# A change to a kernel

A Trainium2 kernel in raw Bass. Each change is traced through the code before it is run; then its result is given, and at the end why.

## The inputs

The reference program's inputs, by name, type and shape:

~~~text
x: float32 [32, 128, 128]
ctx_1024: float32 [32, 128, 128]
g_xattn: float32 [2]
g_ffn: float32 [2]
L0_xattn_w_sim: float32 [384]
L0_xattn_b_sim: float32 [1]
L0_xattn_W_qv: float32 [512, 128]
L0_xattn_b_qv: float32 [128]
L0_ffn_gate_weight: float32 [64, 128]
L0_ffn_e_bias: float32 [64]
L0_ffn_w1: float32 [64, 64, 128]
L0_ffn_w2: float32 [64, 128, 64]
L0_ffn_w3: float32 [64, 64, 128]
L0_ffn_shared_gate: float32 [128, 128]
L0_ffn_shared_up: float32 [128, 128]
L0_ffn_shared_down: float32 [128, 128]
L1_xattn_Wq: float32 [128, 128]
L1_xattn_bq: float32 [128]
L1_xattn_Wk: float32 [128, 128]
L1_xattn_bk: float32 [128]
L1_xattn_Wv: float32 [128, 128]
L1_xattn_bv: float32 [128]
L1_xattn_Wo: float32 [128, 128]
L1_xattn_bo: float32 [128]
L1_ffn_router_w: float32 [8, 128]
L1_ffn_router_bias: float32 [8]
L1_ffn_sw1: float32 [128, 256]
L1_ffn_sw3: float32 [128, 256]
L1_ffn_sw2: float32 [256, 128]
L1_ffn_ew1: float32 [8, 128, 128]
L1_ffn_ew2: float32 [8, 128, 128]
~~~

## The kernel

This version passes the check below. Parts that the changes do not touch are left out, as marked.

~~~python
from contextlib import ExitStack
import concourse.bass as bass
from concourse import mybir
F32 = mybir.dt.float32
BF16 = mybir.dt.bfloat16
I32 = mybir.dt.int32
ALU = mybir.AluOpType
ACT = mybir.ActivationFunctionType
AX = mybir.AxisListType
P = 128
NT = 32
QT = 4
NQ = NT // QT
E0 = 64
# ... lines 15 to 18 left out
E1 = 8
HEADS = 16
HD = P // HEADS
# ... lines 22 to 29 left out
def after(eng, sem, t, per=1):
# ... lines 31 to 35 left out
def pipeline(eng, count, ring, stages):
    last = max(lag for lag, _ in stages)
    first = -(-(last + ring) // ring) * ring
    turns = (count - first) // ring
    def one(s):
        for lag, step in stages:
            t = s - lag
            if 0 <= t < count:
                step(t, t % ring, t // ring)
    for s in range(first):
        one(s)
    with eng.Fori(0, turns) as i:
        for v in range(ring):
            for lag, step in stages:
                c = first + v - lag
                step(i * ring + c, c % ring, i + c // ring)
    for s in range(first + turns * ring, count + last):
        one(s)
def build(nc, A, out, dbg=None):
    ctx = ExitStack()
    with ctx:
# ... lines 57 to 59 left out
        def sem(name):
            if name not in sems:
                sems[name] = ctx.enter_context(nc.semaphore(name))
            return sems[name]
        bank = [ctx.enter_context(nc.psum_tensor(f"bank{k}", [P, 512], F32)) for k in range(8)]
        rows_dram = nc.dram_tensor("token_rows", (NT * P, ROW), F32).ap()
        acc_dram = [nc.dram_tensor(f"expert_sums{j}", (NROWS, P), F32).ap() for j in range(2)]
        x_all = sb("x_all", NT * P)
        xT_all = sb("xT_all", NT * P)
# ... lines 69 to 72 left out
        ones_bf = sb("ones_bf", P, BF16)
        tri_bf = sb("tri_bf", P, BF16)
        ipart = sb("ipart", 1, I32)
        pcol = sb("pcol", 1)
        dump_row = sb("dump_row", 1)
        tile_no = sb("tile_no", NT)
        itile = sb("itile", NT, I32)
        iota_a = sb("iota_a", 16 * E0, BF16)
        iota_b = sb("iota_b", 8 * E0, BF16)
        mod8 = sb("mod8", 8)
        imod8 = sb("imod8", 8, I32)
        same8 = sb("same8", P)
        head_m = sb("head_m", 4)
        ihead = sb("ihead", 4, I32)
        group_m = sb("group_m", 4)
        vmask = sb("vmask", 4 * P)
# ... lines 89 to 91 left out
        rowv = sb("rowv", 512)
        BQV, EB, BO, RB, BSIM, GX, GF, BV = 0, 128, 192, 320, 328, 329, 331, 333
        th = sb("th", 4)
# ... lines 95 to 100 left out
        wnat = sb("wnat", 8 * P)
        wT = sb("wT", 8 * P)
        GATE, SG, SU, SD, WQ, WK, WV, WO = range(8)
        rw_nat = sb("rw_nat", P)
        rwT = sb("rwT", P)
        bqv_row = sb("bqv_row", P)
        bo_row = sb("bo_row", P)
        bv_rep = sb("bv_rep", P)
        sw1 = sb("sw1", 256)
        sw3 = sb("sw3", 256)
        sw2 = sb("sw2", 256)
        ew1 = sb("ew1", E1 * P)
        ew2 = sb("ew2", E1 * P)
# ... lines 114 to 121 left out
        RA = 4
# ... lines 123 to 247 left out
        fh = [carve(512) for _ in range(2)]
        fg = [carve(512) for _ in range(2)]
        eh = [carve(512) for _ in range(2)]
# ... lines 251 to 257 left out
        IDENT_OK, ZEROS_OK, ROWV_OK, WCOL_OK, CONSTS_OK = 2, 5, 6, 8, 31
        BQV_OK, WQV_OK, BO_OK, WO_OK, SD_OK, HEAD_OK, SW_OK = 1, 2, 3, 4, 5, 6, 8
        @block.sync
        def _(sp):
# ... lines 262 to 275 left out
            sp.dma_start(wn[0:E0, GATE, :], A["L0_ffn_gate_weight"]).then_inc(sem("wnat_in"), 16)
            for name, k in (("L0_ffn_shared_gate", SG), ("L0_ffn_shared_up", SU), ("L0_ffn_shared_down", SD),
                            ("L1_xattn_Wq", WQ), ("L1_xattn_Wk", WK), ("L1_xattn_Wv", WV), ("L1_xattn_Wo", WO)):
                sp.dma_start(wn[:, k, :], A[name]).then_inc(sem("wnat_in"), 16)
            sp.dma_start(rw_nat[0:E1, :], A["L1_ffn_router_w"]).then_inc(sem("wnat_in"), 16)
            sp.dma_start(xv[:, 8:NT, :], xd[:, 8:NT, :]).then_inc(sem("x_rest"), 16)
# ... lines 282 to 290 left out
            sp.wait_ge(sem("pool_setup"), ZEROS_OK)
# ... lines 292 to 295 left out
            sp.dma_start(sw1[:, :], A["L1_ffn_sw1"]).then_inc(sem("w_late"), 16)
            sp.dma_start(sw3[:, :], A["L1_ffn_sw3"]).then_inc(sem("w_late"), 16)
# ... lines 298 to 327 left out
            with sp.Fori(0, NQ) as q:
                sp.wait_ge(sem("y_added"), 1 + ((q * E1 + E1) * QT))
# ... lines 330 to 332 left out
            sp.wait_ge(sem("out_done"), 16 * NQ)
            if dbg:
                for k, v in dbg.items():
                    sp.dma_start(v, {"x_all": x_all, "kT_all": kT_all, "v_all": v_all, "slot_tok": slot_tok, "cnt": cnt,
                                     "bo_row": bo_row}[k][:, :]).then_inc(sem("dbg"), 16)
                sp.wait_ge(sem("dbg"), 16 * len(dbg))
        @block.gpsimd
        def _(pool):
            k = [0]
            def link(ins):
                k[0] += 1
                ins.then_inc(sem("pool_setup"), 1)
                pool.wait_ge(sem("pool_setup"), k[0])
            start(pool, "pool")
            link(pool.memset(ident[:, :], 0.0))
            link(pool.affine_select(out=ident[:, :], in_=ident[:, :], compare_op=ALU.not_equal, fill=1.0, base=0,
                               pattern=[[-1, P]], channel_multiplier=1))
            assert k[0] == IDENT_OK
# ... lines 351 to 353 left out
            assert k[0] == ZEROS_OK
            pool.wait_ge(sem("rows_in"), 16 * 7)
            link(pool.partition_broadcast(rowv[:, 0:BV], rowin[0:1, 0:BV]))
            assert k[0] == ROWV_OK
            pool.wait_ge(sem("cols_in"), 16 * 4)
# ... lines 359 to 397 stand in the diff
            def a_gmax(t, u, r):
                pool.wait_ge(sem("max_steps"), t * 3 + 2)
                hold(pool, sem("pool_passed"))
                pool.partition_all_reduce(gmax[u], msim[u], P, bass.bass_isa.ReduceOp.max).then_inc(sem("gmax_done"), 1)
            def a_bias(t, u, r):
                after(pool, sem("x1_done"), t - RA)
                if isinstance(t, int) and t == 0:
                    pool.wait_ge(sem("scaled"), BQV_OK)
                pool.tensor_tensor(xb[u], x_all[:, at(t)], bqv_row[:, :], ALU.add).then_inc(sem("xb_done"), 1)
            def a_pow1(t, u, r):
                after(pool, sem("ve1_done"), t, 3)
                pool.tensor_tensor(rstd1[u], ve1[u], half_pow[:, 0:1], ALU.pow).then_inc(sem("rstd1_done"), 1)
# ... lines 410 to 417 stand in the diff
            pool.wait_ge(sem("xn1T_psum"), NT)
            pool.wait_ge(sem("out_psum"), NT)
            for u in range(2):
                pool.memset(w2T[u], 0.0).then_inc(sem("w2T_zero"), 1)
            pool.memset(s_bf[:, 0:E0], 0.0).then_inc(sem("s_done"), 1)
            def sh_product(q):
                pool.wait_ge(sem("shu_done"), 1 + (q + 1))
                if not isinstance(q, int):
                    pool.wait_ge(sem("shy_psum"), q)
                pool.tensor_tensor(sh_h, sh_s, sh_u, ALU.mult).then_inc(sem("shh_done"), 1)
            def sh_add(q):
                pool.wait_ge(sem("shy_done"), 1 + (q + 1))
                xq = x_all[:, (NQ - 1) * 512:] if isinstance(q, int) else x_all[:, bass.ds(q * 512, 512)]
                pool.tensor_tensor(xq, xq, sh_y, ALU.add).then_inc(sem("shx_done"), 1)
            def running_sums(q):
                pool.wait_ge(sem("m_done"), q + 1)
                for j in range(QT):
                    c = q * (QT * E0) + j * E0
                    pool.wait_ge(sem("s_done"), q * QT + (j + 1))
                    sc_ = (lambda a: slice(a, a + E0)) if isinstance(q, int) else (lambda a: bass.ds(a, E0))
                    pool.tensor_tensor(s_bf[:, sc_(c + E0)], s_bf[:, sc_(c)], m_bf[:, sc_(c)], ALU.add
                                       ).then_inc(sem("s_done"), 1)
            sh_product(0)
            with pool.Fori(0, NQ - 1) as q:
# ... lines 442 to 468 left out
            def c_sum(t, u, r):
                after(pool, sem(f"sums_in{u % 2}"), r * 2 + u // 2, 32)
                after(pool, sem("x2_done"), t - 2)
                pool.tensor_tensor(x2[u], a0[u], a1[u], ALU.add).then_inc(sem("x2a"), 1)
                after(pool, sem("x2a"), t)
                pool.tensor_tensor(x_all[:, at(t)], x2[u], x_all[:, at(t)], ALU.add).then_inc(sem("x2_done"), 1)
# ... lines 475 to 490 left out
            def c_v(t, u, r):
                after(pool, sem("pv_psum"), t - 2)
                pool.tensor_tensor(vbd[u].rearrange("p (h k) -> p h k", h=4),
                                   v_all[:, at(t)].rearrange("p (a k) -> p a k", a=1).broadcast_to([P, 4, P]),
                                   vmask[:, :].rearrange("p (h k) -> p h k", h=4),
                                   ALU.mult).then_inc(sem("vbd_done"), 1)
            def c_row(t, u, r):
                after(pool, sem("srec_done"), t)
                after(pool, sem("rec_psum"), t - 2)
                pool.tensor_tensor(srow[u].rearrange("p (h d) -> p h d", d=HD),
                                   srec[u].rearrange("p (h a) -> p h a", a=1).broadcast_to([P, HEADS, HD]),
                                   ones[:, :].rearrange("p (h d) -> p h d", d=HD), ALU.mult).then_inc(sem("srow_done"), 1)
            def c_bias(t, u, r):
                after(pool, sem("x3_done"), t - 2)
                pool.tensor_tensor(x2b[u], x_all[:, at(t)], bo_row[:, :], ALU.add).then_inc(sem("x2b_done"), 1)
# ... lines 506 to 508 left out
            pipeline(pool, NT, RC, [(4, c_row), (0, c_sum), (1, c_k), (0, c_pow), (3, c_v), (5, d_pow), (1, c_qm),
                                    (4, c_bias)])
        @block.tensor
        def _(pe):
            def T(dst_, src, n=P):
                return pe.transpose(dst_, src, ident[0:n, 0:n])
            start(pe, "pe")
            pe.wait_ge(sem("pool_setup"), IDENT_OK)
            pe.wait_ge(sem("wnat_in"), 16 * 9)
            for k in range(8):
                n = E0 if k == GATE else P
                m = T(bank[k // 4][:, (k % 4) * P:(k % 4) * P + n], wnat[0:n, k * P:(k + 1) * P], n)
                if k % 4 == 3:
                    m.then_inc(sem("wT_psum"), 1)
            T(bank[2][:, 0:E1], rw_nat[0:E1, :], E1).then_inc(sem("wT_psum"), 1)
            pe.wait_ge(sem("wT_done"), 4)
            pe.wait_ge(sem("pool_setup"), WCOL_OK)
            pe.matmul(bank[3][:, 0:P], bv_rep[:, :], wT[:, WO * P:(WO + 1) * P], start=True, stop=True
                      ).then_inc(sem("bvo_psum"), 1)
            pe.wait_ge(sem("pool_setup"), WCOL_OK)
            pe.wait_ge(sem("scaled"), BO_OK)
            pe.wait_ge(sem("scaled"), WQV_OK)
            def a_T(t, u, r):
                after(pe, sem("xn_done"), t)
                after(pe, sem(f"ctx_in{u}"), r, 16)
                after(pe, sem("eT_done"), t - 1, 2)
                b = bank[0]
                T(b[:, 0:P], xn[u])
                T(b[:, P:2 * P], ctx_in[u]).then_inc(sem("T_psum"), 1)
            def a_S(t, u, r):
# ... lines 539 to 544 left out
            def a_PT(t, u, r):
                after(pe, sem("prn_done"), t)
                after(pe, sem("pT_done"), t - 1)
                T(bank[2][:, 0:P], prn[u]).then_inc(sem("pT_psum"), 1)
            def a_HC(t, u, r):
# ... lines 550 to 554 left out
            def a_HQ(t, u, r):
                after(pe, sem("pT_done"), t)
                after(pe, sem("hq_done"), t - 1)
                pe.matmul(bank[3][:, 0:P], ctx_in[u], pT[u], start=True, stop=True).then_inc(sem("hqT_done"), 1)
            def a_OUT(t, u, r):
# ... lines 560 to 562 left out
                after(pe, sem("hq_done"), t)
# ... lines 564 to 568 left out
            def a_XT(t, u, r):
                after(pe, sem("xn1_done"), t)
                after(pe, sem("lg_done"), t - 1)
                T(bank[6][:, 0:P], xn1[u]).then_inc(sem("xn1T_psum"), 1)
            def a_LG(t, u, r):
                after(pe, sem("xn1T_done"), t)
                pe.matmul(bank[6][:, P:2 * P], xn1T[u], wT[:, GATE * P:(GATE + 1) * P], start=True, stop=True
                          ).then_inc(sem("lg_psum"), 1)
            def a_KV(t, u, r):
                after(pe, sem("v_done"), t - 1)
                b = bank[7]
                pe.matmul(b[:, 0:P], wT[:, WK * P:(WK + 1) * P], cT[u], start=True, stop=True)
                pe.matmul(b[:, P:2 * P], cT[u], wT[:, WV * P:(WV + 1) * P], start=True, stop=True
                          ).then_inc(sem("kv_psum"), 1)
            pipeline(pe, NT, RA, [(2, a_S), (4, a_OUT), (3, a_PT), (1, a_T), (5, a_XT), (3, a_HC), (3, a_HQ),
                                  (2, a_KV), (5, a_LG)])
            pe.wait_ge(sem("xT_kept"), NT)
            pe.wait_ge(sem("eT_done"), 2 * NT)
            pe.wait_ge(sem("pr_done"), NT)
            pe.wait_ge(sem("pT_done"), NT)
            pe.wait_ge(sem("scaled"), SD_OK)
            def sh_up(q):
                xq = xT_all[:, 0:512] if isinstance(q, int) else xT_all[:, bass.ds(q * 512, 512)]
                pe.wait_ge(sem("shu_done"), 1 + q)
                pe.matmul(bank[0][:, :], wT[:, SG * P:(SG + 1) * P], xq, start=True, stop=True)
                pe.matmul(bank[1][:, :], wT[:, SU * P:(SU + 1) * P], xq, start=True, stop=True
                          ).then_inc(sem("sh_psum"), 1)
            def sh_down(q):
                pe.wait_ge(sem("shh_done"), 1 + (q + 1))
                pe.wait_ge(sem("shy_done"), 1 + q)
                for j in range(QT):
                    m = pe.matmul(bank[2][:, j * P:(j + 1) * P], sh_h[:, j * P:(j + 1) * P],
                                  wT[:, SD * P:(SD + 1) * P], start=True, stop=True)
                m.then_inc(sem("shy_psum"), 1)
            sh_up(0)
            with pe.Fori(0, NQ - 1) as q:
                sh_up(q + 1)
                sh_down(q)
            sh_down(NQ - 1)
            pe.wait_ge(sem("pool_setup"), CONSTS_OK)
# ... lines 609 to 611 left out
            pe.wait_ge(sem("pool_setup"), ZEROS_OK)
# ... lines 613 to 643 left out
            pe.wait_ge(sem("key_done"), 1 + (NQ))
# ... lines 645 to 647 left out
            pe.wait_ge(sem("hq_done"), NT)
            pe.matmul(bank[3][:, :], same8[:, :], tbl[2][:, :], start=True, stop=True).then_inc(sem("slot_psum"), 1)
            pe.wait_ge(sem("shy_done"), 1 + NQ)
            pe.wait_ge(sem("slot_done"), 1)
            def b_W(t, u, r):
# ... lines 653 to 655 left out
                T(bank[0][:, P:2 * P], w3n[u]).then_inc(sem("w13T_psum"), 1)
                after(pe, sem("w2T_done"), t - 1, 2)
                T(bank[1][:, 0:P], w2n[u]).then_inc(sem("w2T_psum"), 1)
            def b_X(t, u, r):
# ... lines 660 to 662 left out
                T(bank[2][:, P:2 * P], xe[u][:, ROW:ROW + P]).then_inc(sem("xeT_psum"), 1)
# ... lines 664 to 671 left out
            def b_HT(t, u, r):
                after(pe, sem("hh_done"), t)
                after(pe, sem("hhT_done"), t - 1)
                T(bank[4][:, 0:P], hh[u]).then_inc(sem("hhT_psum"), 1)
# ... lines 676 to 683 left out
            def c_XT(t, u, r):
                after(pe, sem("cxn_done"), t)
                after(pe, sem("dlog_done"), t - 6)
                T(bank[0][:, 0:P], cxn[u]).then_inc(sem("cxT_psum"), 1)
# ... lines 688 to 691 left out
            def d_T(t, u, r):
                after(pe, sem("dxn_done"), t)
                after(pe, sem("dlog_done"), t - 1)
                after(pe, sem("q_done"), min(t + 5, NT - 1) if isinstance(t, int) else t + 5)
                T(bank[0][:, 2 * P:3 * P], dxn[u]).then_inc(sem("dxT_psum"), 1)
# ... lines 697 to 733 left out
            def c_RT(t, u, r):
                after(pe, sem("srow_done"), t)
                T(bank[7][:, P:2 * P], srow[u]).then_inc(sem("rec_psum"), 1)
            def c_OUT(t, u, r):
                after(pe, sem("oT_done"), t)
                pe.matmul(bank[7][:, 2 * P:3 * P], oT[u], wT[:, WO * P:(WO + 1) * P], start=True, stop=True
                          ).then_inc(sem("c_out_psum"), 1)
            pe.wait_ge(sem("scaled"), WO_OK)
            of = lambda step, g: lambda t, u, r: step(t, u, g)
            pipeline(pe, NT, RC, [
# ... lines 744 to 749 left out
            pe.wait_ge(sem("ppT_even"), 2 * NT)
            pe.wait_ge(sem("ppT_odd"), 2 * NT)
            pe.wait_ge(sem("x3_done"), NT)
# ... lines 753 to 798 stand in the diff
            act.wait_ge(sem("pool_setup"), ROWV_OK)
            act.activation(th[:, :], rowv[:, GX:GX + 4], ACT.Tanh).then_inc(sem("th_done"), 1)
            act.wait_ge(sem("wT_zero"), 1)
            act.wait_ge(sem("wT_psum"), 3)
            act.activation(wT[:, 0:E0], bank[0][:, 0:E0], ACT.Copy).then_inc(sem("wT_done"), 1)
            act.activation(wT[:, P:4 * P], bank[0][:, P:4 * P], ACT.Copy).then_inc(sem("wT_done"), 1)
            act.activation(wT[:, 4 * P:8 * P], bank[1][:, :], ACT.Copy).then_inc(sem("wT_done"), 1)
            act.activation(rwT[:, 0:E1], bank[2][:, 0:E1], ACT.Copy).then_inc(sem("wT_done"), 1)
            def a_E(t, u, r):
                after(act, sem("T_psum"), t)
                after(act, sem("out_psum"), t - RA)
                after(act, sem("kv_psum"), t - RA)
                act.activation(cT[u], bank[0][:, P:2 * P], ACT.Copy).then_inc(sem("eT_done"), 1)
                act.activation(eT[u], bank[0][:, 0:P], ACT.Copy).then_inc(sem("eT_done"), 1)
            def a_exp(t, u, r):
# ... lines 814 to 817 left out
            def a_eb(t, u, r):
# ... lines 819 to 821 left out
            def a_prn(t, u, r):
                after(act, sem("rs_done"), t)
                after(act, sem("pT_psum"), t - RA)
                act.activation(prn[u], pr[u], ACT.Copy, scale=rs[u]).then_inc(sem("prn_done"), 1)
            def a_pT(t, u, r):
                after(act, sem("pT_psum"), t)
                after(act, sem("hqT_done"), t - RA)
                act.activation(pT[u], bank[2][:, 0:P], ACT.Copy).then_inc(sem("pT_done"), 1)
            def a_hq(t, u, r):
                after(act, sem("hqT_done"), t)
                after(act, sem("out_psum"), t - RA)
                act.activation(hq[u], bank[3][:, 0:P], ACT.Copy).then_inc(sem("hq_done"), 1)
            def a_x1T(t, u, r):
# ... lines 835 to 837 left out
                act.activation(xn1T[u], bank[6][:, 0:P], ACT.Copy).then_inc(sem("xn1T_done"), 1)
            def a_lg(t, u, r):
                after(act, sem("lg_psum"), t)
                act.activation(logits[:, at(t, E0)], bank[6][:, P:P + E0], ACT.Copy).then_inc(sem("lg_done"), 1)
            def a_kv(t, u, r):
                after(act, sem("kv_psum"), t)
                act.activation(kT_all[:, at(t)], bank[7][:, 0:P], ACT.Identity, bias=bk[:, 0:1])
                act.activation(v_all[:, at(t)], bank[7][:, P:2 * P], ACT.Copy).then_inc(sem("v_done"), 1)
            act.wait_ge(sem("cols_in"), 16 * 4)
            pipeline(act, NT, RA, [(3, a_eb), (2, a_exp), (3, a_pT), (1, a_E), (5, a_x1T), (3, a_hq), (2, a_prn),
                                   (2, a_kv), (5, a_lg)])
            act.wait_ge(sem("lg_done"), NT)
            act.activation(sc, logits, ACT.Sigmoid).then_inc(sem("sc_done"), 1)
            for u in range(RA):
                act.wait_ge(sem(f"rows_out{u}"), 16 * (NT // RA))
            def sh_halves(q):
# ... lines 854 to 856 left out
                act.activation(sh_u, bank[1][:, :], ACT.Copy).then_inc(sem("shu_done"), 1)
            def sh_out(q):
                act.wait_ge(sem("shy_psum"), q + 1)
                act.wait_ge(sem("shx_done"), 1 + q)
                act.activation(sh_y, bank[2][:, :], ACT.Copy).then_inc(sem("shy_done"), 1)
            sh_halves(0)
            with act.Fori(0, NQ - 1) as q:
                sh_halves(q + 1)
                sh_out(q)
            sh_out(NQ - 1)
            hv = hot_v.rearrange("p (j v x) -> p j v x", j=QT, v=2)
            hbx = hot_b.rearrange("p (j x) -> p j x", j=QT)
            act.wait_ge(sem("pool_setup"), CONSTS_OK)
            with act.Fori(0, NQ) as q:
# ... lines 871 to 882 left out
            def b_xeT(t, u, r):
                after(act, sem("xeT_psum"), t)
                after(act, sem("h_psum"), t - 2)
                act.activation(xeT[u], bank[2][:, 0:2 * P], ACT.Copy).then_inc(sem("xeT_done"), 1)
# ... lines 887 to 892 left out
            def b_hhT(t, u, r):
                after(act, sem("hhT_psum"), t)
                after(act, sem("y_psum"), t - 2)
                act.activation(hhT[u], bank[4][:, 0:P], ACT.Copy).then_inc(sem("hhT_done"), 1)
            pipeline(act, NPAIR, RB_, [(1, b_w13), (2, b_xeT), (3, b_hhT), (2, b_silu)])
            def c_xT(t, u, r):
                after(act, sem("cxT_psum"), t)
                after(act, sem("q_psum"), t - 2)
                act.activation(cxT[u], bank[0][:, 0:P], ACT.Copy).then_inc(sem("cxT_done"), 1)
# ... lines 902 to 905 left out
            def c_exp(t, u, g):
# ... lines 907 to 909 left out
                for h in range(4):
                    c = g * 4 + h
                    m = act.activation(pexp[g][:, h * P:(h + 1) * P], bank[S_BANK[g]][:, h * P:(h + 1) * P], ACT.Exp,
                                       bias=nmax[u][:, c:c + 1], scale=float(HD) ** -0.5, accum_out=ssum_[u][:, c:c + 1])
                m.then_inc(sem("pexp_done"), 1)
            def c_ppT(t, u, g):
                act.wait_ge(sem("ppT_psum"), t * 4 + (g + 1))
                after(act, sem("pv_psum"), t - 2)
                act.activation(ppT[u][:, g * 512:(g + 1) * 512], bank[4][:, :], ACT.Copy).then_inc(sem("ppT_even"), 1)
            def d_t(t, u, r):
# ... lines 920 to 922 left out
                act.activation(dxT[u], bank[0][:, 2 * P:3 * P], ACT.Copy).then_inc(sem("dxT_done"), 1)
            def d_l(t, u, r):
                after(act, sem("dlog_psum"), t)
                act.activation(dlog[:, at(t, E1)], bank[0][:, 3 * P:3 * P + E1], ACT.Copy).then_inc(sem("dlog_done"), 1)
            of = lambda step, g: lambda t, u, r: step(t, u, g)
            pipeline(act, NT, RC, [
                (3, of(c_exp, 0)), (7, d_l), (3, of(c_exp, 1)), (1, c_xT), (3, of(c_ppT, 0)), (3, of(c_exp, 2)),
                (1, c_q), (3, of(c_exp, 3)), (6, d_t), (3, of(c_ppT, 2)),
            ])
            act.wait_ge(sem("dlog_done"), NT)
            act.activation(dsc, dlog, ACT.Sigmoid).then_inc(sem("dsc_done"), 1)
            with act.Fori(0, NQ) as q:
                for c in range(2):
                    act.wait_ge(sem("f_psum"), q * 2 + (c + 1))
                    act.wait_ge(sem("fh_done"), 1 + (q * 2 + c))
                    act.activation(fg[c], bank[2 - 2 * c][:, :], ACT.Silu).then_inc(sem("fg_done"), 1)
                for e in range(E1):
                    act.wait_ge(sem("eh_psum"), q * E1 + (e + 1))
                    act.wait_ge(sem("ey_psum"), 1 + (q * E1 + (e - 1) if e >= 1 else q * E1))
                    act.activation(eh[e % 2], bank[5 + e % 2][:, :], ACT.Gelu).then_inc(sem("eh_done"), 1)
        @block.vector
        def _(dve):
            k = [0]
            def link(ins):
                k[0] += 1
                ins.then_inc(sem("dve_setup"), 1)
                dve.wait_ge(sem("dve_setup"), k[0])
            start(dve, "dve")
            dve.memset(rwT[:, :], 0.0)
            dve.memset(wT[:, 0:P], 0.0).then_inc(sem("wT_zero"), 1)
            dve.wait_ge(sem("th_done"), 1)
            dve.tensor_scalar(bqv_row[:, :], rowv[:, BQV:BQV + P], th[:, 0:1], None, ALU.mult
                              ).then_inc(sem("scaled"), 1)
            dve.wait_ge(sem("wqv_in"), 16)
            dve.tensor_scalar(wqv[:, :], wqv[:, :], th[:, 0:1], None, ALU.mult).then_inc(sem("scaled"), 1)
            dve.wait_ge(sem("bvo_psum"), 1)
            link(dve.tensor_tensor(bo_row[:, :], bank[3][:, 0:P], rowv[:, BO:BO + P], ALU.add))
            dve.tensor_scalar(bo_row[:, :], bo_row[:, :], th[:, 1:2], None, ALU.mult).then_inc(sem("scaled"), 1)
            dve.tensor_scalar(wT[:, WO * P:(WO + 1) * P], wT[:, WO * P:(WO + 1) * P], th[:, 1:2], None, ALU.mult
# ... lines 962 to 972 stand in the diff
                        first(t, u, r)
                    hold(dve, sem("dve_passed"))
                    dve.bn_stats(s_[u], src[:, at(t)]).then_inc(sem(stats), 1)
# ... lines 976 to 979 left out
                def variance(t, u, r):
                    dve.wait_ge(sem(stats), t * 3 + 2)
                    dve.tensor_scalar(v_[u], m_[u][:, 1:2], EPS, None, ALU.add).then_inc(sem(stats), 1)
                return sums, moments, variance
            def x_there(t, u, r):
                if isinstance(t, int) and t in (0, 8):
                    dve.wait_ge(sem("x_first" if t == 0 else "x_rest"), 16)
            a_sums, a_moments, a_var = norm_steps(x_all, st, mv, ve, "ve_done", x_there)
            def a_xn(t, u, r):
                after(dve, sem("rstd_done"), t)
                after(dve, sem("hc_psum"), t - RA)
                dve.tensor_scalar(xn[u], x_all[:, at(t)], mv[u][:, 0:1], rstd[u], ALU.subtract, ALU.mult
                                  ).then_inc(sem("xn_done"), 1)
            def a_cw(t, u, r):
                dve.wait_ge(sem("eT_done"), t * 2 + 1)
                after(dve, sem("sim_psum"), t - RA)
                dve.tensor_scalar(cw[u], cT[u], wcol[:, 2:3], wcol[:, 0:1], ALU.mult, ALU.add
# ... lines 997 to 1000 left out
            def a_msim(t, u, r):
                dve.wait_ge(sem("max_steps"), t * 3 + 1)
                dve.tensor_scalar(msim[u], mraw[u], rowv[:, BSIM:BSIM + 1], None, ALU.add).then_inc(sem("max_steps"), 1)
            def a_nb(t, u, r):
                dve.wait_ge(sem("max_steps"), t * 3 + 2)
                dve.tensor_scalar(nb[u], msim[u], -1.0, rowv[:, BSIM:BSIM + 1], ALU.mult, ALU.add
# ... lines 1007 to 1023 left out
            def a_eh(t, u, r):
                after(dve, sem("hq_done"), t)
                dve.tensor_tensor(ehT[u], eT[u], hq[u], ALU.mult).then_inc(sem("ehT_done"), 1)
            def a_x1(t, u, r):
                after(dve, sem("out_psum"), t)
                after(dve, sem("xb_done"), t)
                dve.tensor_tensor(x_all[:, at(t)], bank[5][:, 0:P], xb[u], ALU.add).then_inc(sem("x1_done"), 1)
# ... lines 1031 to 1037 left out
                dve.tensor_scalar(xn1[u], x_all[:, at(t)], mv1[u][:, 0:1], rstd1[u], ALU.subtract, ALU.mult
                                  ).then_inc(sem("xn1_done"), 1)
            pipeline(dve, NT, RA, [
# ... lines 1041 to 1046 stand in the diff
            link(dve.tensor_tensor(v3(sfc, E0), v3(sc, E0), eb_b, ALU.add))
            s8v = sfc.rearrange("p (n k) -> p n k", k=8)
            h1, l1 = (b.rearrange("p (n k) -> p n k", k=4) for b in (t1, t2))
# ... lines 1050 to 1074 left out
            with dve.Fori(0, NQ) as q:
                base = q * 9
                n = [0]
                def step(ins):
                    n[0] += 1
                    ins.then_inc(sem("route_steps"), 1)
                    dve.wait_ge(sem("route_steps"), base + n[0])
# ... lines 1082 to 1108 left out
            dve.wait_ge(sem("m_done"), NQ)
# ... lines 1110 to 1117 left out
            with dve.Fori(0, NQ) as q:
                base = q * 4 + 9 * NQ
                n = [0]
                def step(ins):
                    n[0] += 1
                    ins.then_inc(sem("route_steps"), 1)
                    dve.wait_ge(sem("route_steps"), base + n[0])
# ... lines 1125 to 1157 left out
            dve.tensor_copy(filled[:, 0:1], mod8[:, 0:1]).then_inc(sem("tbl_done"), 1)
# ... lines 1159 to 1203 left out
            dve.wait_ge(sem("scaled"), HEAD_OK)
# ... lines 1205 to 1236 left out
            def c_x3(t, u, r):
                after(dve, sem("c_out_psum"), t)
                after(dve, sem("x2b_done"), t)
                dve.tensor_tensor(x_all[:, at(t)], bank[7][:, 2 * P:3 * P], x2b[u], ALU.add).then_inc(sem("x3_done"), 1)
# ... lines 1241 to 1248 left out
            def d_keep(t, u, r):
                after(dve, sem("dxT_done"), t)
                dve.tensor_copy(xT_all[:, at(t)], dxT[u]).then_inc(sem("xT2_kept"), 1)
# ... lines 1252 to 1259 left out
            dve.tensor_scalar(sw2[:, :], sw2[:, :], th[:, 3:4], None, ALU.mult).then_inc(sem("scaled"), 1)
            dve.tensor_scalar(ew2[:, :], ew2[:, :], th[:, 3:4], None, ALU.mult).then_inc(sem("scaled"), 1)
# ... lines 1262 to 1287 left out
            with dve.Fori(0, NQ) as q:
                for c in range(2):
                    dve.wait_ge(sem("fg_done"), q * 2 + (c + 1))
                    dve.wait_ge(sem("fy_psum"), 1 + (q))
                    dve.tensor_tensor(fh[c], bank[3 - 2 * c][:, :], fg[c], ALU.mult).then_inc(sem("fh_done"), 1)
                dve.wait_ge(sem("fy_psum"), 1 + (q + 1))
                xq = x_all[:, bass.ds(q * 512, 512)]
                dve.tensor_tensor(xq, bank[2][:, :], xq, ALU.add).then_inc(sem("fx_done"), 1)
                dve.wait_ge(sem("fx_done"), 1 + (q + 1))
                for e in range(E1):
                    dve.wait_ge(sem("ey_psum"), 1 + (q * E1 + (e + 1)))
                    dve.wait_ge(sem("y_added"), 1 + ((q * E1 + e) * QT))
# ... lines 1300 to 1303 left out
                                                 op0=ALU.mult, op1=ALU.add).then_inc(sem("y_added"), 1)
# ... lines 1305 to 1324 left out
~~~

## The check

Each version is built for the chip and then run in the instruction-level simulator with its race detector on. The run must end, and the outputs must be finite and agree with the reference within bounds. A version can fail by a data race, a semaphore race, a deadlock, NaN or inf, wrong values, a read of memory that it has not written, or a refusal by the build. The simulator fills memory that was never written with NaN and refuses most reads of bytes that still belong to an earlier tile.

## Change 1, to the kernel above

~~~diff
--- before.py
+++ after.py
@@ -359,39 +359,47 @@
             link(pool.tensor_scalar(w2b[:, :], ones[:, :], wcol[:, 1:2], None, ALU.mult))
             link(pool.tensor_scalar(bv_rep[:, :], ones[:, :], bv[:, 0:1], None, ALU.mult))
             assert k[0] == WCOL_OK
-            link(pool.memset(ones_bf[:, :], 1.0))
-            link(pool.memset(tri_bf[:, :], 1.0))
-            link(pool.affine_select(out=tri_bf[:, :], in_=tri_bf[:, :], compare_op=ALU.is_gt, fill=0.0, base=0,
-                                    pattern=[[1, P]], channel_multiplier=-1))
-            link(pool.iota(ipart[:, 0:1], pattern=[[1, 1]], base=0, channel_multiplier=1))
-            link(pool.tensor_copy(pcol[:, :], ipart[:, 0:1]))
-            link(pool.tensor_scalar(dump_row[:, :], pcol[:, :], 1.0, float(NT * P), ALU.mult, ALU.add))
-            link(pool.iota(itile[:, :], pattern=[[1, NT]], base=0, channel_multiplier=0))
-            link(pool.tensor_copy(tile_no[:, :], itile[:, :]))
-            link(pool.iota(iota_a[:, :], pattern=[[0, 8], [1, 16], [0, 8]], base=0, channel_multiplier=0,
-                           allow_small_or_imprecise_dtypes=True))
-            link(pool.iota(iota_b[:, :], pattern=[[1, 8], [0, E0]], base=0, channel_multiplier=0,
-                           allow_small_or_imprecise_dtypes=True))
-            link(pool.iota(imod8[:, :], pattern=[[-1, 8]], base=8, channel_multiplier=1))
-            link(pool.iota(ihead[:, :], pattern=[[-8, 4]], base=32, channel_multiplier=1))
-            link(pool.memset(same8[:, :], 1.0))
-            sv = same8[:, :].rearrange("p (a b) -> p a b", b=8)
-            link(pool.affine_select(out=sv, in_=sv, compare_op=ALU.is_ge, fill=0.0, base=0,
-                                    pattern=[[-8, 16], [0, 8]], channel_multiplier=1))
-            link(pool.affine_select(out=sv, in_=sv, compare_op=ALU.is_ge, fill=0.0, base=7,
-                                    pattern=[[8, 16], [0, 8]], channel_multiplier=-1))
-            link(pool.memset(group_m[:, :], 1.0))
-            link(pool.affine_select(out=group_m[:, :], in_=group_m[:, :], compare_op=ALU.is_ge, fill=0.0, base=0,
-                                    pattern=[[-32, 4]], channel_multiplier=1))
-            link(pool.affine_select(out=group_m[:, :], in_=group_m[:, :], compare_op=ALU.is_ge, fill=0.0, base=31,
-                                    pattern=[[32, 4]], channel_multiplier=-1))
-            link(pool.memset(vmask[:, :], 0.0))
-            vm = vmask[:, :].rearrange("p (x d) -> p x d", d=HD)
-            for h in range(4):
-                vh = vmask[:, h * P:(h + 1) * P].rearrange("p (g h d) -> p g h d", g=4, h=4)
-                link(pool.affine_select(out=vh, in_=vh, compare_op=ALU.not_equal, fill=1.0, base=-h,
-                                        pattern=[[0, 4], [1, 4], [0, HD]], channel_multiplier=0))
-            assert k[0] == CONSTS_OK, k[0]
+            def later_constants(part):
+                if part == 0:
+                    link(pool.memset(ones_bf[:, :], 1.0))
+                    link(pool.memset(tri_bf[:, :], 1.0))
+                    link(pool.affine_select(out=tri_bf[:, :], in_=tri_bf[:, :], compare_op=ALU.is_gt, fill=0.0, base=0,
+                                            pattern=[[1, P]], channel_multiplier=-1))
+                elif part == 1:
+                    link(pool.iota(ipart[:, 0:1], pattern=[[1, 1]], base=0, channel_multiplier=1))
+                    link(pool.tensor_copy(pcol[:, :], ipart[:, 0:1]))
+                    link(pool.tensor_scalar(dump_row[:, :], pcol[:, :], 1.0, float(NT * P), ALU.mult, ALU.add))
+                elif part == 2:
+                    link(pool.iota(itile[:, :], pattern=[[1, NT]], base=0, channel_multiplier=0))
+                    link(pool.tensor_copy(tile_no[:, :], itile[:, :]))
+                    link(pool.iota(imod8[:, :], pattern=[[-1, 8]], base=8, channel_multiplier=1))
+                    link(pool.iota(ihead[:, :], pattern=[[-8, 4]], base=32, channel_multiplier=1))
+                elif part == 3:
+                    link(pool.iota(iota_a[:, :], pattern=[[0, 8], [1, 16], [0, 8]], base=0, channel_multiplier=0,
+                                   allow_small_or_imprecise_dtypes=True))
+                elif part == 4:
+                    link(pool.iota(iota_b[:, :], pattern=[[1, 8], [0, E0]], base=0, channel_multiplier=0,
+                                   allow_small_or_imprecise_dtypes=True))
+                    link(pool.memset(same8[:, :], 1.0))
+                elif part == 5:
+                    sv = same8[:, :].rearrange("p (a b) -> p a b", b=8)
+                    link(pool.affine_select(out=sv, in_=sv, compare_op=ALU.is_ge, fill=0.0, base=0,
+                                            pattern=[[-8, 16], [0, 8]], channel_multiplier=1))
+                    link(pool.affine_select(out=sv, in_=sv, compare_op=ALU.is_ge, fill=0.0, base=7,
+                                            pattern=[[8, 16], [0, 8]], channel_multiplier=-1))
+                elif part == 6:
+                    link(pool.memset(group_m[:, :], 1.0))
+                    link(pool.affine_select(out=group_m[:, :], in_=group_m[:, :], compare_op=ALU.is_ge, fill=0.0,
+                                            base=0, pattern=[[-32, 4]], channel_multiplier=1))
+                    link(pool.affine_select(out=group_m[:, :], in_=group_m[:, :], compare_op=ALU.is_ge, fill=0.0,
+                                            base=31, pattern=[[32, 4]], channel_multiplier=-1))
+                    link(pool.memset(vmask[:, :], 0.0))
+                elif part == 7:
+                    for h in range(4):
+                        vh = vmask[:, h * P:(h + 1) * P].rearrange("p (g h d) -> p g h d", g=4, h=4)
+                        link(pool.affine_select(out=vh, in_=vh, compare_op=ALU.not_equal, fill=1.0, base=-h,
+                                                pattern=[[0, 4], [1, 4], [0, HD]], channel_multiplier=0))
+                    assert k[0] == CONSTS_OK, k[0]
             def a_pow(t, u, r):
                 after(pool, sem("ve_done"), t, 3)
                 pool.tensor_tensor(rstd[u], ve[u], half_pow[:, 0:1], ALU.pow).then_inc(sem("rstd_done"), 1)
@@ -410,8 +418,10 @@
             def a_keep(t, u, r):
                 after(pool, sem("xn1T_done"), t)
                 pool.tensor_copy(xT_all[:, at(t)], xn1T[u]).then_inc(sem("xT_kept"), 1)
-            pool.wait_ge(sem("x_rest"), 16)
-            pipeline(pool, NT, RA, [(2, a_gmax), (4, a_pow1), (3, a_bias), (5, a_keep), (0, a_pow)])
+            def a_constants(t, u, r):
+                if isinstance(t, int):
+                    later_constants(t)
+            pipeline(pool, NT, RA, [(2, a_gmax), (4, a_pow1), (3, a_bias), (5, a_keep), (0, a_pow), (0, a_constants)])
             for u in range(RA):
                 pool.wait_ge(sem(f"rows_out{u}"), 16 * (NT // RA))
             pool.wait_ge(sem("lg_done"), NT)
@@ -753,46 +763,54 @@
             pe.wait_ge(sem("w_late"), 16 * 5)
             pe.wait_ge(sem("dlog_done"), NT)
             pe.wait_ge(sem("scaled"), SW_OK)
-            with pe.Fori(0, NQ) as q:
-                xq = xT_all[:, bass.ds(q * 512, 512)]
-                def shared_up(c):
-                    if c == 0:
-                        pe.wait_ge(sem("fx_done"), 1 + q)
-                    pe.wait_ge(sem("fh_done"), 1 + (q * 2 + c))
-                    pe.matmul(bank[2 - 2 * c][:, :], sw1[:, c * P:(c + 1) * P], xq, start=True, stop=True)
-                    pe.matmul(bank[3 - 2 * c][:, :], sw3[:, c * P:(c + 1) * P], xq, start=True, stop=True
-                              ).then_inc(sem("f_psum"), 1)
-                def shared_down():
-                    pe.wait_ge(sem("fh_done"), 1 + (q * 2 + 2))
-                    for j in range(QT):
-                        for c in range(2):
-                            m = pe.matmul(bank[2][:, j * P:(j + 1) * P], fh[c][:, j * P:(j + 1) * P],
-                                          sw2[:, c * P:(c + 1) * P], start=(c == 0), stop=(c == 1))
-                    m.then_inc(sem("fy_psum"), 1)
-                def up(e):
-                    pe.wait_ge(sem("eh_done"), 1 + (q * E1 + (e - 1) if e >= 1 else q * E1))
-                    pe.matmul(bank[5 + e % 2][:, :], ew1[:, e * P:(e + 1) * P], xq, start=True, stop=True
-                              ).then_inc(sem("eh_psum"), 1)
-                def down(e):
-                    pe.wait_ge(sem("eh_done"), 1 + (q * E1 + (e + 1)))
-                    if e >= 1:
-                        pe.wait_ge(sem("y_added"), 1 + ((q * E1 + (e - 1)) * QT))
-                    else:
-                        pe.wait_ge(sem("y_added"), 1 + (q * (E1 * QT)))
-                    for j in range(QT):
-                        m = pe.matmul(bank[4 if e % 2 else 7][:, j * P:(j + 1) * P], eh[e % 2][:, j * P:(j + 1) * P],
-                                      ew2[:, e * P:(e + 1) * P], start=True, stop=True)
-                    m.then_inc(sem("ey_psum"), 1)
-                shared_up(0)
-                shared_up(1)
-                up(0)
-                up(1)
-                shared_down()
+            def quad(q):
+                return xT_all[:, q * 512:(q + 1) * 512] if isinstance(q, int) else xT_all[:, bass.ds(q * 512, 512)]
+            def shared_up(q, c):
+                if c == 0:
+                    pe.wait_ge(sem("fx_done"), 1 + q)
+                pe.wait_ge(sem("fh_done"), 1 + (q * 2 + c))
+                pe.matmul(bank[2 - 2 * c][:, :], sw1[:, c * P:(c + 1) * P], quad(q), start=True, stop=True)
+                pe.matmul(bank[3 - 2 * c][:, :], sw3[:, c * P:(c + 1) * P], quad(q), start=True, stop=True
+                          ).then_inc(sem("f_psum"), 1)
+            def shared_down(q):
+                pe.wait_ge(sem("fh_done"), 1 + (q * 2 + 2))
+                for j in range(QT):
+                    for c in range(2):
+                        m = pe.matmul(bank[2][:, j * P:(j + 1) * P], fh[c][:, j * P:(j + 1) * P],
+                                      sw2[:, c * P:(c + 1) * P], start=(c == 0), stop=(c == 1))
+                m.then_inc(sem("fy_psum"), 1)
+            def up(q, e):
+                pe.wait_ge(sem("eh_done"), 1 + (q * E1 + (e - 1) if e >= 1 else q * E1))
+                pe.matmul(bank[5 + e % 2][:, :], ew1[:, e * P:(e + 1) * P], quad(q), start=True, stop=True
+                          ).then_inc(sem("eh_psum"), 1)
+            def down(q, e):
+                pe.wait_ge(sem("eh_done"), 1 + (q * E1 + (e + 1)))
+                if e >= 1:
+                    pe.wait_ge(sem("y_added"), 1 + ((q * E1 + (e - 1)) * QT))
+                else:
+                    pe.wait_ge(sem("y_added"), 1 + (q * (E1 * QT)))
+                for j in range(QT):
+                    m = pe.matmul(bank[4 if e % 2 else 7][:, j * P:(j + 1) * P], eh[e % 2][:, j * P:(j + 1) * P],
+                                  ew2[:, e * P:(e + 1) * P], start=True, stop=True)
+                m.then_inc(sem("ey_psum"), 1)
+            def routed(q, more):
+                up(q, 0)
+                up(q, 1)
+                shared_down(q)
                 for e in range(2, E1):
-                    down(e - 2)
-                    up(e)
-                down(E1 - 2)
-                down(E1 - 1)
+                    down(q, e - 2)
+                    up(q, e)
+                if more:
+                    shared_up(q + 1, 0)
+                down(q, E1 - 2)
+                if more:
+                    shared_up(q + 1, 1)
+                down(q, E1 - 1)
+            shared_up(0, 0)
+            shared_up(0, 1)
+            with pe.Fori(0, NQ - 1) as q:
+                routed(q, True)
+            routed(NQ - 1, False)
         @block.scalar
         def _(act):
             start(act, "act")
@@ -962,11 +980,6 @@
                               ).then_inc(sem("scaled"), 1)
             dve.tensor_scalar(wT[:, SD * P:(SD + 1) * P], wT[:, SD * P:(SD + 1) * P], th[:, 2:3], None, ALU.mult
                               ).then_inc(sem("scaled"), 1)
-            dve.wait_ge(sem("pool_setup"), CONSTS_OK)
-            link(dve.tensor_scalar(imod8[:, :], imod8[:, :], 7, None, ALU.bitwise_and))
-            link(dve.tensor_scalar(mod8[:, :], imod8[:, :], 0, None, ALU.is_equal))
-            link(dve.tensor_scalar(ihead[:, :], ihead[:, :], 3, 3, ALU.logical_shift_right, ALU.bitwise_and))
-            dve.tensor_scalar(head_m[:, :], ihead[:, :], 0, None, ALU.is_equal).then_inc(sem("scaled"), 1)
             def norm_steps(src, s_, m_, v_, stats, first=None):
                 def sums(t, u, r):
                     if first:
@@ -1041,6 +1054,11 @@
                 (3, a_ng), (1, a_xn), (2, a_max), (4, a_x1), (2, a_msim), (4, b_sums), (2, a_nb), (4, b_moments),
                 (1, a_cw), (4, b_var), (0, a_sums), (3, a_hcr), (2, a_rs), (0, a_moments), (3, a_hc), (4, a_xn1),
                 (0, a_var), (3, a_ec), (3, a_eh)])
+            dve.wait_ge(sem("pool_setup"), CONSTS_OK)
+            link(dve.tensor_scalar(imod8[:, :], imod8[:, :], 7, None, ALU.bitwise_and))
+            link(dve.tensor_scalar(mod8[:, :], imod8[:, :], 0, None, ALU.is_equal))
+            link(dve.tensor_scalar(ihead[:, :], ihead[:, :], 3, 3, ALU.logical_shift_right, ALU.bitwise_and))
+            dve.tensor_scalar(head_m[:, :], ihead[:, :], 0, None, ALU.is_equal).then_inc(sem("scaled"), 1)
             dve.wait_ge(sem("sc_done"), 1)
             v3 = lambda b, n: b.rearrange("p (t e) -> p t e", e=n)
             eb_b = rowv[:, EB:EB + E0].rearrange("p (a e) -> p a e", a=1).broadcast_to([P, NT, E0])
~~~

### Trace

1. The diff, hunk by hunk.
 - Pool setup: 23 linked constants move into `later_constants(part)`, parts 0 to 7. Semaphore `pool_setup`; buffers `ones_bf` through `vmask`.
 - Pool pipeline: `pool.wait_ge(sem("x_rest"), 16)` goes. A stage `(0, a_constants)` is added.
 - PE tail: `shared_up`, `shared_down`, `up` and `down` take `q`. `shared_up(q+1, 0)` is issued before `down(q, 6)`, and `shared_up(q+1, 1)` before `down(q, 7)`. Banks 0 to 7; semaphores `f_psum`, `fh_done`, `fx_done`, `fy_psum`, `eh_psum`, `ey_psum`, `eh_done`, `y_added`.
 - DVE: the `CONSTS_OK` wait and the `imod8`, `mod8`, `ihead`, `head_m` ops leave the place before the norm steps.
 - DVE: the same five lines return after the A pipeline.

2. Count of links. `WCOL_OK` is 8. Parts 0 to 7 add 3, 3, 4, 1, 2, 2, 4, 4, giving 11, 14, 18, 19, 21, 23, 27, 31. `CONSTS_OK` is 31, so `assert k[0] == CONSTS_OK` holds. Within each chain the order is kept: `ipart` before `pcol` before `dump_row`, `same8` memset before its two selects, `vmask` memset in part 6 before part 7.

3. Are all eight parts issued? The Pool pipeline has ring 4 and largest lag 5, so `first = -(-(5+4)//4)*4 = 12`. The prologue calls lag 0 with t = 0..11 as Python ints. Parts 0 to 7 are emitted and 8 to 11 match no branch. In the `Fori`, t is `i * ring + c`, which is not an int, so nothing is emitted. The epilogue s = 32..36 fails `t < count`. Each part is issued exactly once.

4. Could the moved constants deadlock phase A? The links wait only on Pool's own increments. DVE now waits for `CONSTS_OK` after its pipeline. The printed PE and ACT waits on `CONSTS_OK` come after their A pipelines as well. DVE's numbering through `link` keeps its order, because `bo_row` is still the first link and the moved three follow. `scaled` reaches `HEAD_OK` = 6 in the same place in the sequence, and no printed A step needs that value. This closes for the printed lines.

5. The removed `x_rest` wait. What does it leave for `a_bias`, which reads `x_all[:, at(t)]` on Pool? At s = 11 it reads tile 8. Pool has by then passed `a_pow(10)`, which waits on `ve_done` from DVE. So Pool follows DVE's read of tile 8, and the question becomes what orders DVE with the load.

6. The load is `sp.dma_start(xv[:, 8:NT, :], xd[:, 8:NT, :]).then_inc(sem("x_rest"), 16)`. DVE's guard is `if isinstance(t, int) and t in (0, 8)`, called from `sums` at lag 0. The DVE list has ring RA = 4 and largest lag 4 (`a_x1`, `b_sums`, `b_moments`, `b_var`, `a_xn1`). So `first = -(-(4+4)//4)*4 = 8`, and turns = (32-8)//4 = 6.

7. The DVE prologue by hand: s = 0 gives t = 0, an int, and waits on `x_first`. s = 7 gives t = 7 and no wait. s = 8 is not in the prologue. It is trip i = 0, v = 0 of the `Fori`, where c = 8 and t = `i * 4 + 8`. That is a loop expression, so `isinstance(t, int)` is false and no `x_rest` wait is emitted. A middle trip, i = 3, gives t = 20, also unguarded. The epilogue has no lag-0 call. The DVE guard for 8 is therefore dead code.

8. What ordered it before? Pool waited on `x_rest` before `a_pow(0)`. DVE's `a_xn(0)` waits on `rstd_done`, so every DVE step after it followed the load. Now `a_pow(0)` depends only on `ve_done`, which follows `x_first`. The chain is cut.

9. Is there another edge from the load to DVE's `bn_stats(s_[u], src[:, at(t)])` at tile 8? PE's wait on `wnat_in` covers weight loads, and the `ctx_in` semaphores cover other transfers. The Trainium skill's page on DMA bandwidth and descriptors says completion is not FIFO per issuing engine and that only the full count on a DMA's own semaphore means its data landed. A later `ctx_in` completion is therefore not taken as proof about `x_rest`. Sync lines 282 to 290 and the body of `start` are left out. No printed line supplies an edge. DVE's read of tile 8, and `a_x1`'s later write of it, are unordered with the DMA write.

10. The PE tail, first half. `shared_up(1, 0)` during q = 0 waits for `fx_done` >= 2 and `fh_done` >= 3. The "1 +" waits at q = 0 need one initial count. `fh_done` reaches 3 before `shared_down(0)`, and `fx_done` reaches 2 after it and DVE's add from bank 2. Banks 2 and 3 are free by then. `quad(1)` was complete before the tail. This half closes.

11. Second half. `shared_up(1, 1)` waits for `fh_done` >= 1 + (2 + 1) = 4. After q = 0 the value is 1 + 2 = 3. The fourth count comes from DVE's c = 0 product in its trip q = 1. Before that, DVE must finish e = 7 of trip 0, at `dve.wait_ge(sem("ey_psum"), 1 + (q * E1 + (e + 1)))`, which is 9. At that point `down(0, 0)` to `down(0, 6)` have been issued, giving 1 + 7 = 8. The ninth count is `down(0, 7)`, which PE issues only after `shared_up(1, 1)`.

12. Could the initial `fh_done` be 2 and break the cycle? `shared_down(0)` waits for 3 to mean both products are written. With a start of 2 it would read `fh[1]` early, so a start of 1 is the value that makes that wait sound. PE waits for DVE and DVE waits for PE, so the tail hangs if it is reached.

13. Ranking. The two faults are separate. The unordered access to `x_all` tile 8 stands in phase A, at DVE's first `Fori` trip. The cycle stands in the last phase, after all 32 tiles of the preceding phases. The race is met first by a detector that follows ordering edges, even if the load lands in time by chance. The hang is the alternative if an unprinted line orders the load. The forecast is a data race on `x_all`.

Verdict before the run: it fails with a data race (chance of passing: 2 in 100).

### Result

The version failed with a data race.

~~~text
RaceCondition: Single-core race (core 0)
READ(x_all) without proper synchronization with prior op WRITE(x_all) that updates x_rest to 16, but this READ only waited on x_rest >= 0.
Prior Instruction I-74 :  SP DMACopy out=[dt.float32@x_all_set+1024:[[4096, 128], [128, 24], [1, 128]]] in=[dt.float32@in_x_set+131072:[[512, 32], [16384, 24], [1, 512]]] queue=qSPDynamicHW mode=Copy oob_is_err=True cce_op=AluOpType.bypass single_packet=False dst_dge_shape=(262144, 4, 512, 24, 1048576, 32, 0, 1) ant_dge_precooked=False  update:S[x_rest]+=16
Current Instruction I-6230 : DVE BNStats out=[dt.float32@arena_set+2560:[[26200, 128], [1, 6]]] in=[dt.float32@x_all_set:R[DVE_tmp_6235][[4096, 128], [1, 128]]]  update:S[ve_done]++1
~~~

## Trying a fix

Steps 7 and 8 found it: I-6230, a DVE BNStats, reads x_all tiles written by SP's I-74 after waiting only x_rest >= 0, not 16. The wait fits the prologue's t = 7. Step 11's separate cycle is mended by moving shared_up(q + 1, 1) behind down(q, E1 - 1).

~~~diff
--- before.py
+++ after.py
@@ -804,7 +804,7 @@
                     shared_up(q + 1, 0)
                 down(q, E1 - 2)
+                down(q, E1 - 1)
                 if more:
                     shared_up(q + 1, 1)
-                down(q, E1 - 1)
             shared_up(0, 0)
             shared_up(0, 1)
@@ -996,5 +996,5 @@
                 return sums, moments, variance
             def x_there(t, u, r):
-                if isinstance(t, int) and t in (0, 8):
+                if isinstance(t, int) and t in (0, 7):
                     dve.wait_ge(sem("x_first" if t == 0 else "x_rest"), 16)
             a_sums, a_moments, a_var = norm_steps(x_all, st, mv, ve, "ve_done", x_there)
~~~

DVE now waits for x_rest >= 16 at t = 7, before its loop reads tile 8, and Pool follows through ve_done. In the tail, down(q, 7) supplies ey_psum before PE waits for the next fh_done, while shared_up(q + 1, 0) stays early. The remaining risk is an unprinted step of phase A that relied on DVE's former CONSTS_OK wait, or an unprinted reader of x_all; neither is likely. Chance of passing: 87 in 100.

The patched version passed the check.

The run confirms that the wait at t = 7 cures the race on `x_all` and that the moved line brings no fault in the simulator; no chip ran it. The cycle was never run by itself, so that hunk is not proven. Given up are `bn_stats` of tile 7 ahead of the second load, and the issue of `shared_up(q + 1, 1)` ahead of `down(q, 7)`. A DVE wait before its pipeline would also order the load, but would hold more tiles.

## Why change 1 failed

The deciding rule comes from the Trainium skill's page on DMA bandwidth and descriptors: the full count on a DMA's own semaphore means that its data landed, and completion is not FIFO per issuing engine. The guard for tile 8 was just as dead in the passing kernel. Pool's wait protected it there, through `rstd_done`. A chip would be exposed to stale tiles whenever the load is late (not run).

The trace in hindsight. The forecast was right. Steps 7 and 8 decided it and hold. The result settles step 9's doubt: nothing in the left-out Sync lines or `start` orders the load before the read. Steps 11 and 12 name a second fault, a hang at `shared_up(1, 1)`. That was not run, and the lines that set the initial count are left out, so step 12 infers it from the wait in `shared_down`. The patched version no longer has that cycle, because `down(q, E1 - 1)` is issued first.

To carry over. When a change deletes a wait on a DMA semaphore, check that each access to the loaded data is still ordered after a full-count wait that is really emitted, on the same engine or through another: a guard on a Python integer tile index does nothing once that tile falls inside the hardware loop.
